# DLRM top: embedding lookup, pairwise feature interaction, three-layer MLP

A Trainium2 kernel in raw Bass, and a series of changes to it. Each change is traced through the code, then its result is given.

The kernel handles the batch in tiles of 128 samples, one program per engine, with semaphores as the only order between engines. A few small tables ("hot") are looked up once for all tiles by one-hot matmuls into `found_ps`, while the other features are gathered by GPSIMD into `rows` and turned by TensorE through the two banks of `turned`. Per tile, `grams` forms the feature products in the two `gram` buffers in four chunks, the vector and scalar engines copy them into `pairs`, and three layers follow in `h1_ps`, `gram` and `y_ps`. The PSUM buffers are shared: `gram` also holds `found_ps`, `hot_ids_ps` and the second layer, and `h1_ps` also holds `bottom_ps`, `idsT_ps` and `y_ps`. While one tile runs its layers, the groups of the next tile are turned and copied into `embed`.

## The inputs

The reference program's inputs, by name, type and shape:

~~~text
r_bottom_mlp_out: float32 [512, 128]
ids: int32 [512, 27]
tbl_0: float32 [1250, 128]
tbl_1: float32 [125000, 128]
tbl_2: float32 [12500, 128]
tbl_3: float32 [12500, 128]
tbl_4: float32 [1250, 128]
tbl_5: float32 [1250, 128]
tbl_6: float32 [1000, 128]
tbl_7: float32 [1250, 128]
tbl_8: float32 [1250, 128]
tbl_9: float32 [12500, 128]
tbl_10: float32 [12500, 128]
tbl_11: float32 [1000, 128]
tbl_12: float32 [12500, 128]
tbl_13: float32 [1000, 128]
tbl_14: float32 [1000, 128]
tbl_15: float32 [1250, 128]
tbl_16: float32 [1250, 128]
tbl_17: float32 [1000, 128]
tbl_18: float32 [1250, 128]
tbl_19: float32 [1250, 128]
tbl_20: float32 [12500, 128]
tbl_21: float32 [1000, 128]
tbl_22: float32 [12500, 128]
tbl_23: float32 [1250, 128]
tbl_24: float32 [12500, 128]
tbl_25: float32 [1250, 128]
tbl_26: float32 [1000, 128]
W_top1: float32 [607, 512]
b_top1: float32 [512]
W_top2: float32 [512, 256]
b_top2: float32 [256]
W_top3: float32 [256, 1]
~~~

## The kernel

This version passes the check below.

~~~python
from contextlib import ExitStack
import concourse.bass as bass
from concourse import mybir
F32 = mybir.dt.float32
F32R = mybir.dt.float32r
I32 = mybir.dt.int32
ALU = mybir.AluOpType
ACT = mybir.ActivationFunctionType
P = 128
QUAD = 32
NQ = P // QUAD
FG = 4
HOT_MOST = 7
def runs(features):
    found = []
    for f in features:
        if found and found[-1][0] + found[-1][1] == f:
            found[-1][1] += 1
        else:
            found.append([f, 1])
    return [tuple(r) for r in found]
def build_dlrm(nc, bottom_in, ids_in, tables, W1_in, b1_in, W2_in, b2_in, W3_in, out):
    B, F = ids_in.shape
    D = bottom_in.shape[1]
    H1, H2 = W1_in.shape[1], W2_in.shape[1]
    TILES = B // P
    LAST = TILES - 1
    M1, M2 = H1 // P, H2 // P
    NPAIR = F * (F - 1) // 2
    COLS = F - 1
    JB = -(-COLS // NQ)
    NVEC = M1 + 2 * M2
    SMALL = [f for f in range(F) if tables[f].shape[0] <= 8 * P]
    HOT = SMALL[-HOT_MOST:]
    NH = len(HOT)
    VH = tables[HOT[0]].shape[0]
    KT = -(-VH // P)
    VP = VH // KT
    assert VP * KT == VH and all(tables[f].shape[0] == VH for f in HOT)
    GROUPS = [list(range(f, min(f + FG, a + n))) for a, n in runs([f for f in range(F) if f not in HOT])
              for f in range(a, a + n, FG)]
    GROUPS[-1:] = [GROUPS[-1][:-1], GROUPS[-1][-1:]]
    NG = len(GROUPS)
    AFTER_GRAM, MID_LAYER1, LATE_LAYER1, AFTER_LAYER1, MID_LAYER2 = (
        range(0, 1), range(1, 2), range(2, 3), range(3, NG - 2), range(NG - 2, NG))
    NBANK = [len(range(k, NG, 2)) for k in range(2)]
    def first_tile_groups(h):
        return range(2 * h, min(2 * h + 2, NG)) if h < NH - 1 else range(min(2 * h, NG), NG)
    CHUNK = 8
    CHUNKS = QUAD // CHUNK
    EARLY, LATE = range(0, 2), range(2, CHUNKS)
    GW = P
    assert M1 == 4 and M2 == 2 and D == P and B % P == 0 and F <= QUAD and W1_in.shape[0] == 2 * D + NPAIR
    assert NQ * COLS <= GW
    with ExitStack() as ctx:
        def sb(name, shape, dt=F32):
            return ctx.enter_context(nc.sbuf_tensor(name, shape, dt))
        def psum(name, shape):
            return ctx.enter_context(nc.psum_tensor(name, shape, F32))
        def sem(name):
            return ctx.enter_context(nc.semaphore(name))
        ids = sb("ids", [P, (TILES + 1) * F], I32)
        ids_now = sb("ids_now", [P, F], I32)
        ids_float = sb("ids_float", [P, TILES, F])
        idsT = sb("idsT", [F, TILES * P], F32R)
        pick = sb("pick", [F, NH, P], F32R)
        hot_ids = sb("hot_ids", [P, NH, TILES * P])
        row_ints = sb("row_ints", [P, KT], I32)
        row_number = sb("row_number", [P, KT])
        table_raw = sb("table_raw", [P, 2, KT * D])
        table_hi = sb("table_hi", [P, 2, KT * D], F32R)
        table_lo = sb("table_lo", [P, 2, KT * D], F32R)
        onehot = sb("onehot", [P, 2, KT, TILES * P], F32R)
        found = sb("found", [P, NH, TILES * P])
        rows = sb("rows", [P, F - NH, D])
        embed = sb("embed", [P, QUAD, NQ, QUAD])
        pairs = sb("pairs", [P, JB, P])
        bottom = sb("bottom", [P, TILES, D])
        bottomT = sb("bottomT", [P, TILES * P])
        ident = sb("ident", [P, P])
        w_pairs = sb("w_pairs", [P, JB, H1])
        w_bot = sb("w_bot", [P, 2, H1])
        w_bottom = sb("w_bottom", [P, H1])
        w2 = sb("w2", [P, M1, H2])
        vec_rows = sb("vec_rows", [NVEC, P])
        vecs = sb("vecs", [P, NVEC])
        b1, b2, w3 = vecs[:, 0:M1], vecs[:, M1:M1 + M2], vecs[:, M1 + M2:]
        h1 = sb("h1", [P, M1, P])
        h2 = sb("h2", [P, M2, P])
        y = sb("y", [1, B])
        turned = [psum(f"turned{k}", [P, FG, P]) for k in range(2)]
        gram = [psum(f"gram{k}", [P, CHUNK * GW]) for k in range(2)]
        h1_ps = [psum(f"h1_ps{k}", [P, 4 * P]) for k in range(2)]
        y_ps = h1_ps[1][0:1, P:2 * P]
        bottom_ps, idsT_ps, vecs_ps = h1_ps[0], h1_ps[1], turned[0][:, 0, 0:NVEC]
        found_ps = [gram[(h + NH) % 2][:, 0:TILES * P] for h in range(2)]
        hot_ids_ps = [gram[k][:, 4 * P:4 * P + TILES * P] for k in range(2)]
        ids_loaded = sem("ids_loaded")
        bottom_loaded = sem("bottom_loaded")
        w_bot_loaded = sem("w_bot_loaded")
        w_pairs_loaded = sem("w_pairs_loaded")
        w2_loaded = sem("w2_loaded")
        vecs_loaded = sem("vecs_loaded")
        table_loaded = [sem(f"table_loaded{h}") for h in range(NH)]
        gathered = [sem(f"gathered{f}") for f in range(F)]
        ids_padded = sem("ids_padded")
        ids_staged = sem("ids_staged")
        group_started = sem("group_started")
        w_zeroed = sem("w_zeroed")
        ident_zeroed = sem("ident_zeroed")
        ident_ready = sem("ident_ready")
        rows_counted = sem("rows_counted")
        zeros_set = sem("zeros_set")
        ids_floated = sem("ids_floated")
        row_number_set = sem("row_number_set")
        idsT_turned = sem("idsT_turned")
        idsT_ready = sem("idsT_ready")
        pick_ready = sem("pick_ready")
        hot_ids_spread = sem("hot_ids_spread")
        hot_ids_ready = sem("hot_ids_ready")
        table_hi_ready = sem("table_hi_ready")
        table_split = sem("table_split")
        onehot_ready = sem("onehot_ready")
        hot_summed = sem("hot_summed")
        found_ready = sem("found_ready")
        w_bottom_ready = sem("w_bottom_ready")
        bottom_turned = sem("bottom_turned")
        bottomT_ready = sem("bottomT_ready")
        vecs_turned = sem("vecs_turned")
        vecs_ready = sem("vecs_ready")
        group_turned = sem("group_turned")
        bank_copied = [sem(f"bank{k}_copied") for k in range(2)]
        hot_by_act = sem("hot_by_act")
        hot_by_dve = sem("hot_by_dve")
        gram_ready = sem("gram_ready")
        pairs_by_dve = sem("pairs_by_dve")
        pairs_by_act = sem("pairs_by_act")
        h1_summed = sem("h1_summed")
        h1_by_dve = sem("h1_by_dve")
        h1_by_act = sem("h1_by_act")
        h2_summed = sem("h2_summed")
        h2_by_dve = sem("h2_by_dve")
        h2_by_act = sem("h2_by_act")
        y_summed = sem("y_summed")
        y_ready = sem("y_ready")
        y_stored = sem("y_stored")
        block = ctx.enter_context(nc.Block())
        cold_slot = {f: k for k, f in enumerate(f for g in GROUPS for f in g)}
        def h1_part(m):
            k = 0 if m == M1 - 1 else m // (M1 // 2)
            c = M1 // 2 if m == M1 - 1 else m % (M1 // 2)
            return h1_ps[k][:, c * P:(c + 1) * P]
        def h2_half(m):
            return gram[m // (M2 // 2)][:, (m % (M2 // 2)) * P:(m % (M2 // 2) + 1) * P]
        def copy_group(copy, g):
            f, n = GROUPS[g][0], len(GROUPS[g])
            return copy(embed[:, :, :, f:f + n].rearrange("d g q f -> d q g f"),
                        turned[g % 2][:, 0:n, :].rearrange("d f (q g) -> d q g f", q=NQ))
        def copy_pairs(copy, c, quarters):
            for q in quarters:
                own = gram[c % 2][q * QUAD:(q + 1) * QUAD, :].rearrange("i (g c) -> i c g", c=GW)
                s0 = q * QUAD + c * CHUNK
                for lane in range(NQ):
                    n = len(range(lane, COLS, NQ))
                    first = q * COLS + lane
                    last = copy(pairs[lane * QUAD:(lane + 1) * QUAD, 0:n, s0:s0 + CHUNK],
                                own[:, first:first + NQ * (n - 1) + 1:NQ, :])
            return last
        @block.sync
        def _(sp):
            sp.dma_start(ids[:, 0:TILES * F], ids_in.rearrange("(p t) f -> p (t f)", t=TILES)).then_inc(ids_loaded, 16)
            def load_table(h):
                src = tables[HOT[h]].rearrange("(p k) d -> p (k d)", k=KT)
                for a, b in ((0, VP // 16 * 16), (VP // 16 * 16, VP)):
                    sp.dma_start(table_raw[a:b, h % 2, :], src[a:b, :]).then_inc(table_loaded[h], 16)
            load_table(0)
            sp.dma_start(bottom[:, :, :], bottom_in.rearrange("(p t) d -> p t d", t=TILES)).then_inc(bottom_loaded, 16)
            load_table(1)
            sp.dma_start(vec_rows[0:M1, :], b1_in.rearrange("(m p) -> m p", p=P)).then_inc(vecs_loaded, 16)
            sp.dma_start(vec_rows[M1:M1 + M2, :], b2_in.rearrange("(m p) -> m p", p=P)).then_inc(vecs_loaded, 16)
            sp.dma_start(vec_rows[M1 + M2:, :], W3_in.rearrange("(m p) o -> m (p o)", p=P)).then_inc(vecs_loaded, 16)
            sp.wait_ge(w_zeroed, 2)
            for h in range(2, NH):
                sp.wait_ge(table_split, h - 1)
                load_table(h)
                for j in range(h - 1, F, NH - 2):
                    lane, jb = (j - 1) % NQ, (j - 1) // NQ
                    r0 = D + j * (j - 1) // 2
                    sp.dma_start(w_pairs[lane * QUAD:lane * QUAD + j, jb, :],
                                 W1_in[r0:r0 + j, :]).then_inc(w_pairs_loaded, 16)
            sp.dma_start(w_bot[:, 0, :], W1_in[0:D, :]).then_inc(w_bot_loaded, 16)
            sp.dma_start(w_bot[:, 1, :], W1_in[D + NPAIR:, :]).then_inc(w_bot_loaded, 16)
            sp.dma_start(w2[:, :, :], W2_in.rearrange("(m p) n -> p m n", p=P)).then_inc(w2_loaded, 16)
            sp.wait_ge(y_ready, TILES + 1)
            sp.dma_start(out.rearrange("b o -> o b"), y[:, :]).then_inc(y_stored, 16)
            sp.wait_ge(y_stored, 16)
        @block.gpsimd
        def _(pool):
            pool.memset(ident[:, :], 0.0).then_inc(ident_zeroed, 1)
            pool.wait_ge(ident_zeroed, 1)
            pool.affine_select(out=ident[:, :], in_=ident[:, :], compare_op=ALU.not_equal, fill=1.0,
                               base=0, pattern=[[-1, P]], channel_multiplier=1).then_inc(ident_ready, 1)
            pool.iota(row_ints[:, :], [[1, KT]], 0, KT).then_inc(rows_counted, 1)
            pool.memset(w_pairs[:, 3:, :], 0.0).then_inc(w_zeroed, 1)
            with pool.Fori(0, TILES) as t:
                for n, group in enumerate(GROUPS):
                    pool.wait_ge(ids_staged, t * NG + n + 1)
                    pool.sem_inc(group_started, 1)
                    for f in group:
                        pool.indirect_dma_start(
                            out=rows[:, cold_slot[f], :], out_offset=None, in_=tables[f],
                            in_offset=bass.IndirectOffsetOnAxis(ap=ids_now[:, f:f + 1], axis=0),
                        ).then_inc(gathered[f], 16)
        @block.tensor
        def _(pe):
            pe.wait_ge(ident_ready, 1)
            def warm_up(n):
                for _ in range(n):
                    pe.transpose(turned[1][:, 0, :], ident[:, :], ident[:, :])
            warm_up(9)
            pe.wait_ge(ids_floated, 1)
            for t in range(TILES):
                last = pe.transpose(idsT_ps[0:F, t * P:(t + 1) * P], ids_float[:, t, :], ident[:, :])
            last.then_inc(idsT_turned, 1)
            warm_up(4)
            pe.wait_ge(idsT_ready, 1)
            pe.wait_ge(pick_ready, 1)
            def spread_ids(h):
                if h >= 2:
                    pe.wait_ge(hot_ids_ready, h - 1)
                pe.matmul(hot_ids_ps[h % 2], pick[:, h, :], idsT[:, :], start=True, stop=True).then_inc(hot_ids_spread, 1)
            spread_ids(0)
            spread_ids(1)
            def turn_bottom():
                pe.wait_ge(bottom_loaded, 16)
                for t in range(TILES):
                    last = pe.transpose(bottom_ps[:, t * P:(t + 1) * P], bottom[:, t, :], ident[:, :])
                last.then_inc(bottom_turned, 1)
            def turn_vecs():
                pe.wait_ge(vecs_loaded, 48)
                pe.transpose(vecs_ps, vec_rows[:, :], ident[0:NVEC, 0:NVEC]).then_inc(vecs_turned, 1)
                pe.wait_ge(vecs_ready, 1)
            def turn(t, groups, first=False):
                for g in groups or ():
                    if not (first and g < 2):
                        pe.wait_ge(bank_copied[g % 2], t * NBANK[g % 2] + g // 2)
                    for k, f in enumerate(GROUPS[g]):
                        pe.wait_ge(gathered[f], (t + 1) * 16)
                        last = pe.transpose(turned[g % 2][:, k, :], rows[:, cold_slot[f], :], ident[:, :])
                    last.then_inc(group_turned, 1)
            def look_up(h):
                pe.wait_ge(table_split, h + 1)
                if h >= 2:
                    pe.wait_ge(found_ready, h - 1)
                for kt in range(KT):
                    pe.wait_ge(onehot_ready, h * KT + kt + 1)
                    for part in (table_hi, table_lo):
                        last = pe.matmul(found_ps[h % 2], part[0:VP, h % 2, kt * D:(kt + 1) * D],
                                         onehot[0:VP, h % 2, kt, :], start=(kt == 0 and part is table_hi),
                                         stop=(kt == KT - 1 and part is table_lo))
                last.then_inc(hot_summed, 1)
            def grams(t, chunks):
                for c in chunks:
                    if c >= 2:
                        pe.wait_ge(pairs_by_dve, t * CHUNKS + c - 1)
                        pe.wait_ge(pairs_by_act, t * CHUNKS + c - 1)
                    for g in range(CHUNK):
                        four = embed[:, c * CHUNK + g, :, :]
                        last = pe.matmul(gram[c % 2][:, g * GW:g * GW + NQ * COLS],
                                         four, four[:, :, 1:F], start=True, stop=True)
                    last.then_inc(gram_ready, 1)
            def layer1_bottom(t):
                for m in range(M1):
                    pe.matmul(h1_part(m), w_bottom[:, m * P:(m + 1) * P], bottomT[:, bass.ds(t * P, P)],
                              start=(m % (M1 // 2) == 0), stop=False, skip_group_check=True)
            def layer1_pairs(m):
                for jb in range(JB):
                    last = pe.matmul(h1_part(m), w_pairs[:, jb, m * P:(m + 1) * P], pairs[:, jb, :],
                                     start=False, stop=(jb == JB - 1), skip_group_check=True)
                last.then_inc(h1_summed, 1)
            def layer2(m, ks):
                for k in ks:
                    last = pe.matmul(h2_half(m), w2[:, k, m * P:(m + 1) * P], h1[:, k, :],
                                     start=(k == 0), stop=(k == M1 - 1))
                return last
            def layer3(t):
                for k in range(M2):
                    pe.wait_ge(h2_by_act if k else h2_by_dve, t + 1)
                    last = pe.matmul(y_ps, w3[:, k:k + 1], h2[:, k, :], start=(k == 0), stop=(k == M2 - 1))
                last.then_inc(y_summed, 1)
            def tile(t, turns):
                grams(t, LATE)
                turn(t + 1, turns and AFTER_GRAM)
                pe.wait_ge(y_ready, t + 1)
                layer1_bottom(t)
                pe.wait_ge(pairs_by_dve, (t + 1) * CHUNKS)
                pe.wait_ge(pairs_by_act, (t + 1) * CHUNKS)
                layer1_pairs(0)
                layer1_pairs(1)
                turn(t + 1, turns and MID_LAYER1)
                layer1_pairs(2)
                turn(t + 1, turns and LATE_LAYER1)
                pe.wait_ge(h1_by_dve, 3 * t + 2)
                layer1_pairs(3)
                turn(t + 1, turns and AFTER_LAYER1)
                pe.wait_ge(h1_by_act, t + 1)
                layer2(0, range(M1 - 1))
                pe.wait_ge(h1_by_dve, 3 * t + 3)
                layer2(0, range(M1 - 1, M1)).then_inc(h2_summed, 1)
                turn(t + 1, turns and MID_LAYER2)
                layer2(1, range(M1)).then_inc(h2_summed, 1)
                if turns:
                    pe.wait_ge(hot_by_act, t + 2)
                    for k in range(2):
                        pe.wait_ge(bank_copied[k], (t + 2) * NBANK[k])
                    pe.wait_ge(h2_by_dve, t + 1)
                    grams(t + 1, EARLY[:1])
                    pe.wait_ge(h2_by_act, t + 1)
                    grams(t + 1, EARLY[1:])
                layer3(t)
            turn_bottom()
            for h in range(NH):
                if h + 2 < NH:
                    spread_ids(h + 2)
                look_up(h)
                if h == 0:
                    turn_vecs()
                turn(0, first_tile_groups(h), True)
            pe.wait_ge(bottomT_ready, 1)
            pe.wait_ge(zeros_set, 2)
            pe.wait_ge(w_bottom_ready, 1)
            pe.wait_ge(w_pairs_loaded, 16 * COLS)
            pe.wait_ge(w2_loaded, 16)
            pe.wait_ge(hot_by_act, 1)
            pe.wait_ge(hot_by_dve, 1)
            for k in range(2):
                pe.wait_ge(bank_copied[k], NBANK[k])
            pe.wait_ge(found_ready, NH - 1)
            grams(0, EARLY[:1])
            pe.wait_ge(found_ready, NH)
            grams(0, EARLY[1:])
            with pe.Fori(0, LAST) as t:
                tile(t, True)
            tile(LAST, False)
        @block.vector
        def _(dve):
            def stage_ids(t, n):
                f, count = GROUPS[n][0], len(GROUPS[n])
                dve.tensor_copy(ids_now[:, f:f + count], ids[:, bass.ds(t * F + f, count)]).then_inc(ids_staged, 1)
            def split_table(h):
                dve.wait_ge(table_hi_ready, h + 1)
                if h >= 2:
                    dve.wait_ge(hot_summed, h - 1)
                dve.tensor_tensor(table_lo[0:VP, h % 2, :], table_raw[0:VP, h % 2, :], table_hi[0:VP, h % 2, :],
                                  ALU.subtract).then_inc(table_split, 1)
            def make_onehot(h):
                dve.wait_ge(hot_ids_ready, h + 1)
                for kt in range(KT):
                    dve.tensor_scalar(onehot[0:VP, h % 2, kt, :], hot_ids[0:VP, h, :],
                                      row_number[0:VP, kt:kt + 1], None, ALU.is_equal).then_inc(onehot_ready, 1)
            def groups(t, which, copy=True):
                for g in which or ():
                    dve.wait_ge(group_turned, t * NG + g + 1)
                    stage_ids(t + 1, g)
                    if copy and g % 2 == 0:
                        copy_group(dve.tensor_copy, g).then_inc(bank_copied[0], 1)
            def relu1(t, ms):
                for m in ms:
                    dve.wait_ge(h1_summed, M1 * t + max(m + 1, 2))
                    dve.tensor_scalar(h1[:, m, :], h1_part(m), b1[:, m:m + 1], 0.0, ALU.add, ALU.max).then_inc(h1_by_dve, 1)
            def relu2(t):
                dve.wait_ge(h2_summed, t * M2 + 1)
                for m in range(M2 // 2):
                    last = dve.tensor_scalar(h2[:, m, :], h2_half(m), b2[:, m:m + 1], 0.0, ALU.add, ALU.max)
                last.then_inc(h2_by_dve, 1)
            dve.memset(ids[:, TILES * F:], 0).then_inc(ids_padded, 1)
            dve.memset(w_pairs[:, 0:3, :], 0.0).then_inc(w_zeroed, 1)
            dve.wait_ge(rows_counted, 1)
            dve.tensor_copy(row_number[:, :], row_ints[:, :]).then_inc(row_number_set, 1)
            dve.wait_ge(ids_padded, 1)
            dve.wait_ge(ids_loaded, 16)
            stage_ids(0, 0)
            dve.tensor_copy(ids_float[:, :, :].rearrange("p t f -> p (t f)"), ids[:, 0:TILES * F]).then_inc(ids_floated, 1)
            for n in range(1, NG):
                stage_ids(0, n)
            dve.memset(embed[:, :, :, F:QUAD], 0.0).then_inc(zeros_set, 1)
            dve.wait_ge(idsT_turned, 1)
            dve.tensor_copy(idsT[:, :], idsT_ps[0:F, :]).then_inc(idsT_ready, 1)
            dve.memset(pairs[:, JB - 1, :], 0.0).then_inc(zeros_set, 1)
            dve.wait_ge(row_number_set, 1)
            for h in range(NH):
                split_table(h)
                make_onehot(h)
                if h == 0:
                    dve.wait_ge(zeros_set, 2)
                else:
                    groups(0, first_tile_groups(h - 1), False)
            groups(0, first_tile_groups(NH - 1), False)
            dve.wait_ge(hot_summed, NH)
            dve.tensor_copy(embed[:, :, :, HOT[-1]].rearrange("d g q -> d q g"),
                            found_ps[(NH - 1) % 2][:, 0:P].rearrange("d (q g) -> d q g", q=NQ)).then_inc(hot_by_dve, 1)
            dve.wait_ge(w_bot_loaded, 32)
            dve.tensor_tensor(w_bottom[:, :], w_bot[:, 0, :], w_bot[:, 1, :], ALU.add).then_inc(w_bottom_ready, 1)
            dve.wait_ge(vecs_ready, 1)
            def tile(t, turns):
                for c in range(CHUNKS):
                    dve.wait_ge(gram_ready, t * CHUNKS + c + 1)
                    copy_pairs(dve.tensor_copy, c, range(NQ // 2)).then_inc(pairs_by_dve, 1)
                groups(t + 1, turns and AFTER_GRAM)
                relu1(t, (0, 1))
                groups(t + 1, turns and MID_LAYER1)
                groups(t + 1, turns and LATE_LAYER1)
                relu1(t, (3,))
                groups(t + 1, turns and AFTER_LAYER1)
                relu2(t)
                groups(t + 1, turns and MID_LAYER2)
            with dve.Fori(0, LAST) as t:
                tile(t, True)
            tile(LAST, False)
        @block.scalar
        def _(act):
            def groups(t, which, alone=False):
                for g in which or ():
                    if alone or g % 2 == 1:
                        act.wait_ge(group_turned, t * NG + g + 1)
                        copy_group(act.copy, g).then_inc(bank_copied[g % 2], 1)
            def copy_hot(t, features):
                for f, n in runs(features):
                    h = HOT.index(f)
                    last = act.copy(embed[:, :, :, f:f + n].rearrange("d g q f -> d f q g"),
                                    found[:, h:h + n, bass.ds(t * P, P)].rearrange("d f (q g) -> d f q g", q=NQ))
                return last
            def relu1(t):
                act.wait_ge(h1_summed, M1 * t + 3)
                act.activation(h1[:, 2, :], h1_part(2), ACT.Relu, bias=b1[:, 2:3]).then_inc(h1_by_act, 1)
            def relu2(t):
                act.wait_ge(h2_summed, t * M2 + 2)
                for m in range(M2 // 2, M2):
                    last = act.activation(h2[:, m, :], h2_half(m), ACT.Relu, bias=b2[:, m:m + 1])
                last.then_inc(h2_by_act, 1)
            def take_y(t):
                act.wait_ge(y_summed, t + 1)
                act.copy(y[0:1, bass.ds(t, P, TILES)], y_ps).then_inc(y_ready, 1)
            act.wait_ge(ident_ready, 1)
            for h, f in enumerate(HOT):
                last = act.copy(pick[:, h, :], ident[0:F, f:f + 1].broadcast_to([F, P]))
            last.then_inc(pick_ready, 1)
            def take_ids(h):
                act.wait_ge(hot_ids_spread, h + 1)
                act.copy(hot_ids[:, h, :], hot_ids_ps[h % 2]).then_inc(hot_ids_ready, 1)
            def take_hi(h):
                act.wait_ge(table_loaded[h], 32)
                act.copy(table_hi[0:VP, h % 2, :], table_raw[0:VP, h % 2, :]).then_inc(table_hi_ready, 1)
            take_hi(0)
            take_ids(0)
            take_ids(1)
            take_hi(1)
            act.wait_ge(zeros_set, 2)
            for h in range(NH):
                if h + 2 < NH:
                    take_ids(h + 2)
                if h > 0:
                    act.wait_ge(found_ready, h)
                    last = copy_hot(0, HOT[h - 1:h])
                    if h == NH - 1:
                        last.then_inc(hot_by_act, 1)
                act.wait_ge(hot_summed, h + 1)
                if h == NH - 1:
                    act.wait_ge(hot_by_dve, 1)
                act.copy(found[:, h, :], found_ps[h % 2]).then_inc(found_ready, 1)
                if h == 0:
                    act.wait_ge(vecs_turned, 1)
                    act.copy(vecs[:, :], vecs_ps).then_inc(vecs_ready, 1)
                    act.wait_ge(bottom_turned, 1)
                    act.copy(bottomT[:, :], bottom_ps[:, :]).then_inc(bottomT_ready, 1)
                if h + 2 < NH:
                    take_hi(h + 2)
                groups(0, first_tile_groups(h), True)
            act.wait_ge(vecs_ready, 1)
            act.wait_ge(found_ready, NH)
            act.sem_inc(y_ready, 1)
            def take_pairs(t, chunks):
                for c in chunks:
                    act.wait_ge(gram_ready, t * CHUNKS + c + 1)
                    copy_pairs(act.copy, c, range(NQ // 2, NQ)).then_inc(pairs_by_act, 1)
            def tile(t, turns):
                take_pairs(t, LATE)
                groups(t + 1, turns and AFTER_GRAM)
                if turns:
                    copy_hot(t + 1, HOT).then_inc(hot_by_act, 1)
                groups(t + 1, turns and MID_LAYER1)
                relu1(t)
                groups(t + 1, turns and LATE_LAYER1)
                groups(t + 1, turns and AFTER_LAYER1)
                groups(t + 1, turns and MID_LAYER2)
                relu2(t)
                take_pairs(t + 1, turns and EARLY or ())
                take_y(t)
            take_pairs(0, EARLY)
            with act.Fori(0, LAST) as t:
                tile(t, True)
            tile(LAST, False)
def kernel(**inputs):
    import numpy as np
    import concourse.bacc as bacc
    from concourse.bass_utils import run_bass_kernel_spmd as run
    F = inputs["ids"].shape[1]
    names = (["r_bottom_mlp_out", "ids"] + [f"tbl_{f}" for f in range(F)]
             + ["W_top1", "b_top1", "W_top2", "b_top2", "W_top3"])
    nc = bacc.Bacc("TRN2", target_bir_lowering=False, num_devices=1)
    arrays, aps = {}, {}
    for name in names:
        a = np.ascontiguousarray(inputs[name])
        arrays[f"in_{name}"] = a
        aps[name] = nc.dram_tensor(f"in_{name}", a.shape, mybir.dt.from_np(a.dtype), kind="ExternalInput").ap()
    out = nc.dram_tensor("out_y", (inputs["ids"].shape[0], 1), F32, kind="ExternalOutput").ap()
    build_dlrm(nc, aps["r_bottom_mlp_out"], aps["ids"], [aps[f"tbl_{f}"] for f in range(F)],
               aps["W_top1"], aps["b_top1"], aps["W_top2"], aps["b_top2"], aps["W_top3"], out)
    return run(nc, [arrays], core_ids=[0]).results[0]["out_y"]
~~~

## The check

Each version is built for the chip and then run in the instruction-level simulator with its race detector on. The run must end, and the outputs must be finite and agree with the reference within bounds. A version can fail by a data race (a PSUM bank conflict among them), a semaphore race, a deadlock, NaN or inf, wrong values, a read of memory that it has not written, or a refusal by the build. The simulator fills memory that was never written with NaN and refuses most reads of bytes that still belong to an earlier tile.

## Change 1, to the kernel above

~~~diff
--- before.py
+++ after.py
@@ -10,7 +10,7 @@
 QUAD = 32
 NQ = P // QUAD
 FG = 4
-HOT_MOST = 7
+HOT_MOST = 6
 def runs(features):
     found = []
     for f in features:
@@ -93,7 +93,7 @@
         h1_ps = [psum(f"h1_ps{k}", [P, 4 * P]) for k in range(2)]
         y_ps = h1_ps[1][0:1, P:2 * P]
         bottom_ps, idsT_ps, vecs_ps = h1_ps[0], h1_ps[1], turned[0][:, 0, 0:NVEC]
-        found_ps = [gram[(h + NH) % 2][:, 0:TILES * P] for h in range(2)]
+        found_ps = [gram[k][:, 0:TILES * P] for k in range(2)]
         hot_ids_ps = [gram[k][:, 4 * P:4 * P + TILES * P] for k in range(2)]
         ids_loaded = sem("ids_loaded")
         bottom_loaded = sem("bottom_loaded")
@@ -191,7 +191,7 @@
             sp.dma_start(w_bot[:, 0, :], W1_in[0:D, :]).then_inc(w_bot_loaded, 16)
             sp.dma_start(w_bot[:, 1, :], W1_in[D + NPAIR:, :]).then_inc(w_bot_loaded, 16)
             sp.dma_start(w2[:, :, :], W2_in.rearrange("(m p) n -> p m n", p=P)).then_inc(w2_loaded, 16)
-            sp.wait_ge(y_ready, TILES + 1)
+            sp.wait_ge(y_ready, TILES)
             sp.dma_start(out.rearrange("b o -> o b"), y[:, :]).then_inc(y_stored, 16)
             sp.wait_ge(y_stored, 16)
         @block.gpsimd
@@ -291,7 +291,7 @@
             def tile(t, turns):
                 grams(t, LATE)
                 turn(t + 1, turns and AFTER_GRAM)
-                pe.wait_ge(y_ready, t + 1)
+                pe.wait_ge(y_ready, t)
                 layer1_bottom(t)
                 pe.wait_ge(pairs_by_dve, (t + 1) * CHUNKS)
                 pe.wait_ge(pairs_by_act, (t + 1) * CHUNKS)
@@ -478,7 +478,6 @@
                 groups(0, first_tile_groups(h), True)
             act.wait_ge(vecs_ready, 1)
             act.wait_ge(found_ready, NH)
-            act.sem_inc(y_ready, 1)
             def take_pairs(t, chunks):
                 for c in chunks:
                     act.wait_ge(gram_ready, t * CHUNKS + c + 1)
@@ -492,8 +491,8 @@
                 relu1(t)
                 groups(t + 1, turns and LATE_LAYER1)
                 groups(t + 1, turns and AFTER_LAYER1)
+                relu2(t)
                 groups(t + 1, turns and MID_LAYER2)
-                relu2(t)
                 take_pairs(t + 1, turns and EARLY or ())
                 take_y(t)
             take_pairs(0, EARLY)
~~~

The change lowers HOT_MOST to 6, indexes found_ps by k, drops the initial increment of y_ready and lowers its waits by one, and moves the scalar engine's relu2 ahead of its MID_LAYER2 copies. Two things are to be checked: whether layer1_bottom(t) writes h1_ps[1] only after take_y(t-1) has read y_ps, and whether the second h2_summed increment needs no copy that now follows relu2.

`h1_part(2)` is columns 0 to 127 of `h1_ps[1]` and `y_ps` is columns 128 to 255 of the same 512-column bank. `take_y` is now the only code that raises `y_ready`, once a tile. `pe.wait_ge(y_ready, t)` before `layer1_bottom(t)` therefore covers `take_y(0)` to `take_y(t-1)`. At t = 0 it asks for nothing, and the bank's earlier reader, the vector copy of `idsT_ps`, lies behind `pe.wait_ge(idsT_ready, 1)`. The sync engine's `TILES` matches the `TILES` takes.

`relu2(t)` on the scalar engine waits for `h2_summed` 2t + 2, raised by `layer2(1, range(M1))` after `turn` of groups NG-2 and NG-1. Those turns wait for `g // 2` copies of tile t + 1 in their bank, so the last copies needed are groups NG-4 and NG-3. Both engines copy these before their `relu2`, so nothing that now follows `relu2` is needed.

With six hot tables the last one, h = 5, sums into `gram[1]`, clear of the `gram[0]` written after five increments of `found_ready`.

Verdict: it passes the check.

Result: the version passed the check.

## Change 2, on top of change 1

~~~diff
--- before.py
+++ after.py
@@ -291,7 +291,6 @@
             def tile(t, turns):
                 grams(t, LATE)
                 turn(t + 1, turns and AFTER_GRAM)
-                pe.wait_ge(y_ready, t)
                 layer1_bottom(t)
                 pe.wait_ge(pairs_by_dve, (t + 1) * CHUNKS)
                 pe.wait_ge(pairs_by_act, (t + 1) * CHUNKS)
~~~

The change removes the tensor engine's wait on y_ready that stood before layer1_bottom in tile. Two things are to be checked: whether layer1_bottom(t) starts writing the bank of h1_ps[1] only after take_y(t-1) has read y_ps from it, and whether layer3(t) overwrites y_ps only after that same read.

The scalar engine ends a tile with `take_pairs(t + 1, turns and EARLY or ())` and then `take_y(t)`, which reads row 0, columns 128 to 255 of `h1_ps[1]`. After `layer3(t-1)` the tensor engine enters tile t. `grams(t, LATE)` waits for `pairs_by_act` 4t + 1 and 4t + 2, raised by the EARLY chunks, which stand ahead of `take_y(t-1)`. `turn(t + 1, turns and AFTER_GRAM)` waits for copies of tile t, already counted in tile t-1.

With m = 2, `layer1_bottom(t)` then writes columns 0 to 127 of `h1_ps[1]` on 128 partitions. From t = 1 on, no wait passed so far covers `take_y(t-1)`. The Trainium skill's page "PSUM — Partial Sum Buffer" says two engines may not touch one bank in one quadrant together, even at disjoint columns, and both are in quadrant 0.

`layer3(t)` comes after `pe.wait_ge(pairs_by_act, (t + 1) * CHUNKS)`, raised by `take_pairs(t, LATE)` behind `take_y(t-1)` in the scalar FIFO. That write is ordered; the one in `layer1_bottom` races.

Verdict: it fails with a data race.

Result: the version failed with a data race.

~~~text
PsumBankConflict: PSUM bank conflict (core 0): PE WRITE(h1_ps1) and the earlier Activation READ(h1_ps1) both use PSUM bank 7, partitions 0-31, and nothing orders them: the earlier instruction is Activation instruction #99 and engine PE is only synchronized with Activation instructions through #98. Two engines may not access one 2048-byte PSUM bank within the same 32-partition quadrant at the same time, reads included and whether or not their bytes overlap (here partitions 0-0 on Activation and 0-127 on PE): the bank is one single-ported RAM per partition and the hardware does not arbitrate. On trn2 the NEFF runs to completion and NRT reports TRAINIUM_NC_ERROR_TYPE_PSUM_COLLISION (NRT_EXEC_COMPLETED_WITH_ERR, code 1004), a colliding read can return corrupted data and a colliding Activation or DVE write is mostly dropped; measured for every pairing of a PE write, an Activation read or write and a DVE read or write in one block, clean across quadrants and across banks. Order the two with a semaphore wait, or put them on different banks. (neuron-cc's scheduler fences such pairs, in a pass concourse does not run; Tile serializes the accesses to each PSUM bank.)
[cut]
~~~

## Change 3, to the kernel above

~~~diff
--- before.py
+++ after.py
@@ -93,7 +93,7 @@
         h1_ps = [psum(f"h1_ps{k}", [P, 4 * P]) for k in range(2)]
         y_ps = h1_ps[1][0:1, P:2 * P]
         bottom_ps, idsT_ps, vecs_ps = h1_ps[0], h1_ps[1], turned[0][:, 0, 0:NVEC]
-        found_ps = [gram[(h + NH) % 2][:, 0:TILES * P] for h in range(2)]
+        found_ps = [gram[k][:, 0:TILES * P] for k in range(2)]
         hot_ids_ps = [gram[k][:, 4 * P:4 * P + TILES * P] for k in range(2)]
         ids_loaded = sem("ids_loaded")
         bottom_loaded = sem("bottom_loaded")
~~~

The change makes found_ps[k] lie in gram[k] whatever NH is, with NH still 7. Two things are to be checked: whether found_ps and hot_ids_ps still occupy separate banks of each gram buffer, and whether grams(0, EARLY[:1]), which follows a wait for NH - 1 on found_ready, writes gram[0] only after every read of found_ps there is done.

Each `gram` buffer has `CHUNK * GW` = 1024 fp32 columns, two banks of 512. `hot_ids_ps[k]` starts at column 512 and must end by 1024, so `TILES * P` is at most 512 and `found_ps[k]`, from column 0, stays in the first bank. The new index swaps buffers, not columns, so the banks stay separate.

With seven tables the last is h = 6, and 6 % 2 = 0: `look_up(6)` now sums into `gram[0]`, where `(0 + 7) % 2` had put it in `gram[1]`. The scalar line `act.copy(found[:, h, :], found_ps[h % 2]).then_inc(found_ready, 1)` counts once a table, so `NH - 1` = 6 covers h = 0 to 5 only.

The tensor engine's other waits do not reach the seventh copy. `hot_by_act` is raised ahead of it, `hot_by_dve` is what that copy itself waits for, and `first_tile_groups(6)` starts at group 12, which at most 25 cold features reach only if the seven hot ones all stand apart among them; otherwise it is empty. Chunk 0 of `grams` thus writes `gram[0]` while the scalar engine may still read that bank in the same quadrants: a race.

Verdict: it fails with a data race.

Result: the version failed with a data race.

~~~text
PsumBankConflict: PSUM bank conflict (core 0): PE WRITE(gram0) and the earlier Activation READ(gram0) both use PSUM bank 2, partitions 0-31, and nothing orders them: the earlier instruction is Activation instruction #44 and engine PE is only synchronized with Activation instructions through #43. Two engines may not access one 2048-byte PSUM bank within the same 32-partition quadrant at the same time, reads included and whether or not their bytes overlap (here partitions 0-127 on Activation and 0-127 on PE): the bank is one single-ported RAM per partition and the hardware does not arbitrate. On trn2 the NEFF runs to completion and NRT reports TRAINIUM_NC_ERROR_TYPE_PSUM_COLLISION (NRT_EXEC_COMPLETED_WITH_ERR, code 1004), a colliding read can return corrupted data and a colliding Activation or DVE write is mostly dropped; measured for every pairing of a PE write, an Activation read or write and a DVE read or write in one block, clean across quadrants and across banks. Order the two with a semaphore wait, or put them on different banks. (neuron-cc's scheduler fences such pairs, in a pass concourse does not run; Tile serializes the accesses to each PSUM bank.)
[cut]
~~~

## Change 4, to the kernel above

~~~diff
--- before.py
+++ after.py
@@ -67,6 +67,9 @@
         hot_ids = sb("hot_ids", [P, NH, TILES * P])
         row_ints = sb("row_ints", [P, KT], I32)
         row_number = sb("row_number", [P, KT])
+        minus_row = sb("minus_row", [P, 1])
+        one = sb("one", [P, 1])
+        distance = sb("distance", [P, TILES * P])
         table_raw = sb("table_raw", [P, 2, KT * D])
         table_hi = sb("table_hi", [P, 2, KT * D], F32R)
         table_lo = sb("table_lo", [P, 2, KT * D], F32R)
@@ -121,6 +124,9 @@
         table_hi_ready = sem("table_hi_ready")
         table_split = sem("table_split")
         onehot_ready = sem("onehot_ready")
+        minus_row_set = sem("minus_row_set")
+        distance_ready = sem("distance_ready")
+        onehot_by_act = sem("onehot_by_act")
         hot_summed = sem("hot_summed")
         found_ready = sem("found_ready")
         w_bottom_ready = sem("w_bottom_ready")
@@ -222,7 +228,7 @@
             for t in range(TILES):
                 last = pe.transpose(idsT_ps[0:F, t * P:(t + 1) * P], ids_float[:, t, :], ident[:, :])
             last.then_inc(idsT_turned, 1)
-            warm_up(4)
+            warm_up(5)
             pe.wait_ge(idsT_ready, 1)
             pe.wait_ge(pick_ready, 1)
             def spread_ids(h):
@@ -253,7 +259,10 @@
                 if h >= 2:
                     pe.wait_ge(found_ready, h - 1)
                 for kt in range(KT):
-                    pe.wait_ge(onehot_ready, h * KT + kt + 1)
+                    if kt < KT - 1:
+                        pe.wait_ge(onehot_ready, h * (KT - 1) + kt + 1)
+                    else:
+                        pe.wait_ge(onehot_by_act, h + 1)
                     for part in (table_hi, table_lo):
                         last = pe.matmul(found_ps[h % 2], part[0:VP, h % 2, kt * D:(kt + 1) * D],
                                          onehot[0:VP, h % 2, kt, :], start=(kt == 0 and part is table_hi),
@@ -355,7 +364,7 @@
                                   ALU.subtract).then_inc(table_split, 1)
             def make_onehot(h):
                 dve.wait_ge(hot_ids_ready, h + 1)
-                for kt in range(KT):
+                for kt in range(KT - 1):
                     dve.tensor_scalar(onehot[0:VP, h % 2, kt, :], hot_ids[0:VP, h, :],
                                       row_number[0:VP, kt:kt + 1], None, ALU.is_equal).then_inc(onehot_ready, 1)
             def groups(t, which, copy=True):
@@ -377,6 +386,8 @@
             dve.memset(w_pairs[:, 0:3, :], 0.0).then_inc(w_zeroed, 1)
             dve.wait_ge(rows_counted, 1)
             dve.tensor_copy(row_number[:, :], row_ints[:, :]).then_inc(row_number_set, 1)
+            dve.tensor_scalar(minus_row[:, :], row_ints[:, KT - 1:KT], -1.0, None, ALU.mult).then_inc(minus_row_set, 1)
+            dve.memset(one[:, :], 1.0).then_inc(minus_row_set, 1)
             dve.wait_ge(ids_padded, 1)
             dve.wait_ge(ids_loaded, 16)
             stage_ids(0, 0)
@@ -451,14 +462,29 @@
             def take_hi(h):
                 act.wait_ge(table_loaded[h], 32)
                 act.copy(table_hi[0:VP, h % 2, :], table_raw[0:VP, h % 2, :]).then_inc(table_hi_ready, 1)
+            def make_onehot(h):
+                act.wait_ge(hot_ids_ready, h + 1)
+                if h > 0:
+                    act.wait_ge(onehot_by_act, h)
+                act.activation(distance[0:VP, :], hot_ids[0:VP, h, :], ACT.Square,
+                               bias=minus_row[0:VP, :]).then_inc(distance_ready, 1)
+                act.wait_ge(distance_ready, h + 1)
+                if h >= 2:
+                    act.wait_ge(hot_summed, h - 1)
+                act.activation(onehot[0:VP, h % 2, KT - 1, :], distance[0:VP, :], ACT.Relu,
+                               bias=one[0:VP, :], scale=-1.0).then_inc(onehot_by_act, 1)
             take_hi(0)
             take_ids(0)
             take_ids(1)
             take_hi(1)
+            act.wait_ge(minus_row_set, 2)
+            make_onehot(0)
             act.wait_ge(zeros_set, 2)
             for h in range(NH):
                 if h + 2 < NH:
                     take_ids(h + 2)
+                if h + 1 < NH:
+                    make_onehot(h + 1)
                 if h > 0:
                     act.wait_ge(found_ready, h)
                     last = copy_hot(0, HOT[h - 1:h])
~~~

The change has the scalar engine build the last one-hot slice of each hot table with Square and Relu through distance, and adds one warm-up transpose. Two things are to be checked: whether onehot[:, h % 2, KT - 1, :] is rewritten only after look_up(h - 2) has read it, and whether every wait in the scalar make_onehot can be met without a later scalar instruction.

The Relu for table h writes `onehot[0:VP, h % 2, KT - 1, :]`, a slot last used by table h - 2. For h >= 2 it follows `act.wait_ge(hot_summed, h - 1)`. The last matmul of each `look_up` raises `hot_summed`, and matmuls complete in program order, so h - 1 increments mean `look_up(0)` to `look_up(h - 2)` have read their slices. `look_up(h)` in turn waits for `onehot_by_act` h + 1, and for the vector slices by `h * (KT - 1) + kt + 1`.

Pass h of the scalar loop calls `make_onehot(h + 1)`. Its `hot_ids_ready` h + 2 is supplied by `take_ids(0)` to `take_ids(h + 1)`, all issued earlier. `onehot_by_act` h + 1 comes from the preceding Relus, and `distance_ready` h + 2 from the Square just issued and those before it. Its `hot_summed` h was already waited for in pass h - 1 as `act.wait_ge(hot_summed, h + 1)`.

`minus_row_set` gets its two increments from the vector engine, which needs only `rows_counted` for them. Every wait is met by earlier work, and `distance` is never rewritten under a Relu.

Verdict: it passes the check.

Result: the version passed the check.

## Change 5, on top of change 4

~~~diff
--- before.py
+++ after.py
@@ -10,7 +10,7 @@
 QUAD = 32
 NQ = P // QUAD
 FG = 4
-HOT_MOST = 7
+HOT_MOST = 6
 def runs(features):
     found = []
     for f in features:
@@ -44,8 +44,10 @@
     AFTER_GRAM, MID_LAYER1, LATE_LAYER1, AFTER_LAYER1, MID_LAYER2 = (
         range(0, 1), range(1, 2), range(2, 3), range(3, NG - 2), range(NG - 2, NG))
     NBANK = [len(range(k, NG, 2)) for k in range(2)]
+    def gathered_after(h):
+        return sum(sum(map(len, GROUPS[:g + 1])) <= 6 + 4 * h for g in range(NG)) if h < NH - 1 else NG
     def first_tile_groups(h):
-        return range(2 * h, min(2 * h + 2, NG)) if h < NH - 1 else range(min(2 * h, NG), NG)
+        return range(gathered_after(h - 1) if h > 0 else 0, gathered_after(h))
     CHUNK = 8
     CHUNKS = QUAD // CHUNK
     EARLY, LATE = range(0, 2), range(2, CHUNKS)
@@ -95,7 +97,7 @@
         gram = [psum(f"gram{k}", [P, CHUNK * GW]) for k in range(2)]
         h1_ps = [psum(f"h1_ps{k}", [P, 4 * P]) for k in range(2)]
         y_ps = h1_ps[1][0:1, P:2 * P]
-        bottom_ps, idsT_ps, vecs_ps = h1_ps[0], h1_ps[1], turned[0][:, 0, 0:NVEC]
+        bottom_ps, idsT_ps, vecs_ps = h1_ps[0], h1_ps[1], h1_ps[1][:, 0:NVEC]
         found_ps = [gram[(h + NH) % 2][:, 0:TILES * P] for h in range(2)]
         hot_ids_ps = [gram[k][:, 4 * P:4 * P + TILES * P] for k in range(2)]
         ids_loaded = sem("ids_loaded")
@@ -245,7 +247,6 @@
             def turn_vecs():
                 pe.wait_ge(vecs_loaded, 48)
                 pe.transpose(vecs_ps, vec_rows[:, :], ident[0:NVEC, 0:NVEC]).then_inc(vecs_turned, 1)
-                pe.wait_ge(vecs_ready, 1)
             def turn(t, groups, first=False):
                 for g in groups or ():
                     if not (first and g < 2):
@@ -328,18 +329,12 @@
                     grams(t + 1, EARLY[1:])
                 layer3(t)
             turn_bottom()
+            turn_vecs()
             for h in range(NH):
                 if h + 2 < NH:
                     spread_ids(h + 2)
                 look_up(h)
-                if h == 0:
-                    turn_vecs()
                 turn(0, first_tile_groups(h), True)
-            pe.wait_ge(bottomT_ready, 1)
-            pe.wait_ge(zeros_set, 2)
-            pe.wait_ge(w_bottom_ready, 1)
-            pe.wait_ge(w_pairs_loaded, 16 * COLS)
-            pe.wait_ge(w2_loaded, 16)
             pe.wait_ge(hot_by_act, 1)
             pe.wait_ge(hot_by_dve, 1)
             for k in range(2):
@@ -348,6 +343,11 @@
             grams(0, EARLY[:1])
             pe.wait_ge(found_ready, NH)
             grams(0, EARLY[1:])
+            pe.wait_ge(bottomT_ready, 1)
+            pe.wait_ge(zeros_set, 2)
+            pe.wait_ge(w_bottom_ready, 1)
+            pe.wait_ge(w_pairs_loaded, 16 * COLS)
+            pe.wait_ge(w2_loaded, 16)
             with pe.Fori(0, LAST) as t:
                 tile(t, True)
             tile(LAST, False)
@@ -407,11 +407,11 @@
                 else:
                     groups(0, first_tile_groups(h - 1), False)
             groups(0, first_tile_groups(NH - 1), False)
+            dve.wait_ge(w_bot_loaded, 32)
+            dve.tensor_tensor(w_bottom[:, :], w_bot[:, 0, :], w_bot[:, 1, :], ALU.add).then_inc(w_bottom_ready, 1)
             dve.wait_ge(hot_summed, NH)
             dve.tensor_copy(embed[:, :, :, HOT[-1]].rearrange("d g q -> d q g"),
                             found_ps[(NH - 1) % 2][:, 0:P].rearrange("d (q g) -> d q g", q=NQ)).then_inc(hot_by_dve, 1)
-            dve.wait_ge(w_bot_loaded, 32)
-            dve.tensor_tensor(w_bottom[:, :], w_bot[:, 0, :], w_bot[:, 1, :], ALU.add).then_inc(w_bottom_ready, 1)
             dve.wait_ge(vecs_ready, 1)
             def tile(t, turns):
                 for c in range(CHUNKS):
~~~

The change lowers HOT_MOST to 6, reschedules first_tile_groups, moves vecs_ps into h1_ps[1], moves five tensor-engine waits after the first grams, and builds w_bottom earlier. Two things are to be checked: whether grams(0, EARLY) reads embed[:, :, :, F:QUAD] only after its memset, and whether layer1_bottom(0) writes h1_ps[1] only after vecs_ps has been copied to vecs.

The memset of `embed[:, :, :, F:QUAD]` and that of `pairs[:, JB - 1, :]` each raise `zeros_set`. The vector engine runs `dve.wait_ge(zeros_set, 2)` in pass h = 0 of its table loop, and only later issues the copy that ends in `.then_inc(hot_by_dve, 1)`. `pe.wait_ge(hot_by_dve, 1)` still stands before `grams(0, EARLY[:1])`. The chain memset, `zeros_set`, `hot_by_dve`, `grams` orders the read without the moved wait.

`vecs_ps` is now columns of `h1_ps[1]`. `turn_vecs` writes it after `pe.wait_ge(idsT_ready, 1)`, so the vector read of `idsT_ps` is done. The scalar copy to `vecs` raises `vecs_ready`; the scalar engine later waits for that, then for `found_ready`, then runs `act.sem_inc(y_ready, 1)`. `tile(0, True)` has `pe.wait_ge(y_ready, t + 1)`, one increment, ahead of `layer1_bottom(0)`. `take_y(0)` cannot supply it, since it needs the later `layer3(0)`.

The other moved waits stand before the tile loop, where `bottomT`, `w_bottom`, `w_pairs` and `w2` are first read.

Verdict: it passes the check.

Result: the version passed the check.

## Change 6, to the kernel above

~~~diff
--- before.py
+++ after.py
@@ -214,15 +214,10 @@
         @block.tensor
         def _(pe):
             pe.wait_ge(ident_ready, 1)
-            def warm_up(n):
-                for _ in range(n):
-                    pe.transpose(turned[1][:, 0, :], ident[:, :], ident[:, :])
-            warm_up(9)
             pe.wait_ge(ids_floated, 1)
             for t in range(TILES):
                 last = pe.transpose(idsT_ps[0:F, t * P:(t + 1) * P], ids_float[:, t, :], ident[:, :])
             last.then_inc(idsT_turned, 1)
-            warm_up(4)
             pe.wait_ge(idsT_ready, 1)
             pe.wait_ge(pick_ready, 1)
             def spread_ids(h):
~~~

The change deletes warm_up and both of its calls, so the tensor engine no longer transposes ident into turned[1] before the id work. Two things are to be checked: whether every part of turned[1] that copy_group reads is written by turn beforehand, and whether the transposes into idsT_ps still follow the writes of ident and ids_float.

`copy_group` reads `turned[g % 2][:, 0:n, :]` with `n = len(GROUPS[g])`. `turn` runs `for k, f in enumerate(GROUPS[g])` and transposes into `turned[g % 2][:, k, :]`, so k covers exactly slots 0 to n - 1. The last transpose raises `group_turned`, and each copy waits for `t * NG + g + 1`; matmuls complete in program order, so that count covers all n slots. `warm_up` wrote only slot 0 of `turned[1]`, which group 1 writes for itself before the first copy from that bank. The deleted transposes raised no semaphore, so no count shifts.

`pe.wait_ge(ident_ready, 1)` still opens the tensor block. It is raised by `affine_select`, which itself waits on `ident_zeroed` for the memset of `ident`. `pe.wait_ge(ids_floated, 1)` follows directly and is raised by the one vector copy that fills all `TILES * F` columns of `ids_float`.

The `TILES` transposes into `idsT_ps` stand behind both waits, and the last raises `idsT_turned` for the vector read.

Verdict: it passes the check.

Result: the version passed the check.

## Change 7, on top of change 4

~~~diff
--- before.py
+++ after.py
@@ -464,8 +464,6 @@
                 act.copy(table_hi[0:VP, h % 2, :], table_raw[0:VP, h % 2, :]).then_inc(table_hi_ready, 1)
             def make_onehot(h):
                 act.wait_ge(hot_ids_ready, h + 1)
-                if h > 0:
-                    act.wait_ge(onehot_by_act, h)
                 act.activation(distance[0:VP, :], hot_ids[0:VP, h, :], ACT.Square,
                                bias=minus_row[0:VP, :]).then_inc(distance_ready, 1)
                 act.wait_ge(distance_ready, h + 1)
~~~

The change removes the wait on onehot_by_act that preceded the Square activation in the scalar engine's make_onehot. Two things are to be checked: whether the Square for table h writes distance only after the Relu for table h - 1 has read it, and whether each Relu reads the distance that its own table's Square has finished writing.

`distance` is one buffer for all tables. On the scalar queue `make_onehot(0)` issues its Square and its Relu; then come `act.wait_ge(zeros_set, 2)`, `take_ids(2)` and `make_onehot(1)`, whose Square overwrites `distance`. None of these waits covers the Relu of table 0. `zeros_set` comes from vector memsets, and `hot_ids_spread` 3 from `spread_ids(2)`, which waits for `hot_ids_ready` 1 and stands before `look_up(0)`. `hot_ids_ready` 2 was reached by `take_ids(1)`, issued before that Relu. The Relu itself raises only `onehot_by_act`, which the scalar engine no longer waits for.

Queue order does not stand in for it. The Trainium skill's page "ScalarE: Activation LUTs" reports that back-to-back ACTIVATEs overlap by about 93 ns, so issue of a later one does not show completion of an earlier one. The Square at h = 1 writes `distance` with no order behind the Relu's read: a data race.

The other direction holds. `act.wait_ge(distance_ready, h + 1)` stands between each Square and its Relu, and the h + 1 increments include that table's own Square.

Verdict: it fails with a data race.

Result: the version failed with a data race.

~~~text
RaceCondition: Single-core race (core 0)
WRITE(distance) without proper synchronization with prior op READ(distance) which is Activation instruction #13, but this WRITE is only synchronized with Activation instructions through #12.
Prior Instruction I-1108 : ACT Activation wait:S[distance_ready]>=1 out=[dt.float32r@onehot_set+3584:[[8192, 125], [1, 512]]] in=[dt.float32@distance_set:[[512, 125], [1, 512]], dt.float32@one_set:[[1, 125], [1, 1]], -1, 0] func=ActivationFunctionType.Relu  update:S[onehot_by_act]++1
Current Instruction I-1113 : ACT Activation wait:S[hot_ids_ready]>=2 out=[dt.float32@distance_set:[[512, 125], [1, 512]]] in=[dt.float32@hot_ids_set+512:[[3584, 125], [1, 512]], dt.float32@minus_row_set:[[1, 125], [1, 1]], 1, 0] func=ActivationFunctionType.Square  update:S[distance_ready]++1
~~~
